# A change to a kernel

A Trainium2 kernel in Tile for eight cores. Each change is traced through the code before it is run; then its result is given, and at the end why.

## The inputs

From the reference program:

~~~python
kernel_name = 'mk_seq_postln_d1_jaxref_r4_0c6e3d'
_drawn_inputs = setup_float32
def setup_float32(seed: int=0):
    np.random.seed(seed)
    _w = jnp.asarray
    def _L0_attn_setup():
        import jax, jax.numpy as jnp
        import numpy as np
        import math
        DIM = 256
        HEADS = 16
        HEAD_DIM = DIM // HEADS
        B, N = (1, 1024)
        key = jax.random.key(0)
        k1, k2, k3, k4 = jax.random.split(key, 4)
        content = jax.random.normal(k1, (B, N, DIM), dtype=jnp.float32)
        Wq = jnp.eye(DIM, dtype=jnp.float32) + 0.02 * jax.random.normal(k2, (DIM, DIM), dtype=jnp.float32)
        Wk = jnp.eye(DIM, dtype=jnp.float32) + 0.02 * jax.random.normal(k3, (DIM, DIM), dtype=jnp.float32)
        Wv = jnp.eye(DIM, dtype=jnp.float32) + 0.02 * jax.random.normal(k4, (DIM, DIM), dtype=jnp.float32)
        return {'content': content, 'Wq': Wq, 'Wk': Wk, 'Wv': Wv}
    _L0_attn_in = _L0_attn_setup()
    def _L0_ffn_setup():
        import jax, jax.numpy as jnp
        import numpy as np
        import math
        DMODEL = 256
        DFF = 1024
        NUM_EXPERTS = 8
        TOPK = 2
        CAP_FACTOR = 1.25
        EPS = 1.1920929e-07
        def _trunc_normal(key, shape, fan_in, scale=1.0):
            std = scale * (1.0 / fan_in) ** 0.5
            return jax.random.truncated_normal(key, -2.0, 2.0, shape, jnp.float32) * std
        key = jax.random.key(0)
        ks = jax.random.split(key, 5)
        return {'x': jax.random.normal(ks[0], (2, 512, DMODEL), jnp.float32), 'router_weight': _trunc_normal(ks[1], (NUM_EXPERTS, DMODEL), DMODEL), 'ff_pre_act_weight': _trunc_normal(ks[2], (NUM_EXPERTS, DFF, DMODEL), DMODEL), 'gate_weight': _trunc_normal(ks[3], (NUM_EXPERTS, DFF, DMODEL), DMODEL), 'ff_post_act_weight': _trunc_normal(ks[4], (NUM_EXPERTS, DMODEL, DFF), DFF)}
    _L0_ffn_in = _L0_ffn_setup()
    _d = {'L0_attn_content': _L0_attn_in['content'], 'L0_attn_Wq': _L0_attn_in['Wq'], 'L0_attn_Wk': _L0_attn_in['Wk'], 'L0_attn_Wv': _L0_attn_in['Wv'], 'L0_ffn_router_weight': _L0_ffn_in['router_weight'], 'L0_ffn_ff_pre_act_weight': _L0_ffn_in['ff_pre_act_weight'], 'L0_ffn_gate_weight': _L0_ffn_in['gate_weight'], 'L0_ffn_ff_post_act_weight': _L0_ffn_in['ff_post_act_weight']}
    _x0 = _d['L0_attn_content']
    _d['L0_attn_content'] = jax.random.normal(jax.random.fold_in(jax.random.key(0), 1), (2, 2048, 256), dtype=_x0.dtype)
    del _x0
    return _d
def setup_float32(seed=0):
    import zlib
    import numpy as np
    out = dict(_drawn_inputs(seed))
    spreads = {}
    factors = {}
    for name, (base, spread) in spreads.items():
        noise = np.random.default_rng([zlib.crc32(name.encode()), seed]).standard_normal(out[name].shape)
        drawn = base * np.exp(spread * noise) if base else spread * noise
        out[name] = jnp.asarray(drawn.astype(out[name].dtype))
    for name, factor in factors.items():
        out[name] = (out[name] * factor).astype(out[name].dtype)
    return out
def setup_inputs():
    return {k: jnp.asarray(v).astype(jnp.bfloat16) for k, v in setup_float32(0).items()}
~~~

## The kernel

This version passes the check below. Parts that the changes do not touch are left out, as marked.

~~~python
import ml_dtypes
import numpy as np
import concourse.bass as bass
import concourse.tile as tile
from concourse import mybir
AF = mybir.ActivationFunctionType
ALU = mybir.AluOpType
AX = mybir.AxisListType
F32 = mybir.dt.float32
BF16 = mybir.dt.bfloat16
I32 = mybir.dt.int32
U32 = mybir.dt.uint32
N = 2048
D = 256
NH = 16
HD = 16
E = 8
DFF = 1024
NQ = 512
CHUNKS = (256, 256)
SLOTS = {256: 104, 128: 64}
W = 104
CF = 204
SHIFT = 50.0
LIM = 120.0
REC_MAX = 1e30
CAP = 1280.0
EPS_LN = 1e-5
EPS = 1.1920929e-07
GROUPS = [list(range(8))]
def input_shard_spec():
    e = (("core_a", "core_b", "hbm"), None, None)
    return {
        "L0_attn_content": ("core_a", None, None),
        "L0_ffn_ff_pre_act_weight": e,
        "L0_ffn_gate_weight": e,
        "L0_ffn_ff_post_act_weight": e,
    }
def _consts():
    cb = np.zeros((128, 512 + W), np.float32)
    cb[:, 0:128] = np.eye(128)
    cb[:, 128:256] = np.triu(np.ones((128, 128)), 1)
    cb[:, 256:384] = 1.0
    cb[:, 384:384 + W] = np.arange(1, W + 1)[None]
    cb[:, 384 + W:] = np.kron(np.eye(4), np.ones((32, 32)))
    cf = np.zeros((128, CF), np.float32)
    cf[:, 0:128] = np.eye(128)
    cf[:, 128:136] = np.arange(8)[None]
    for h in range(4):
        cf[32 * h + 16, 136] = 1.0
        for i in range(17):
            cf[32 * h + i, 144 + 17 * (h // 2) + i] = 1.0
        cf[32 * h:32 * h + 32, 178 + h % 2] = 1.0
        cf[32 * h + 16, 180 + h % 2] = -4 * SHIFT
    cf[:, 185:193] = CAP
    k = np.arange(128)[:, None]
    i = np.arange(32)[None]
    mk = np.stack([(k <= 4 * i + c) for c in range(4)]).astype(np.float32)
    b = ml_dtypes.bfloat16
    cq = np.zeros((8, 128, 8), np.float32)
    for c in range(8):
        for t in range(4):
            cq[c, :, t] = 4 * (128 * t + np.arange(128)) + c % 4
            cq[c, :, 4 + t] = cq[c, :, t] + 2048 * (c // 4)
    return cb.astype(b), cf, mk.astype(b), cq
def kernel(tc, ins, outs):
    nc = tc.nc
# ... lines 68 to 75 left out
    with ExitStack() as st:
        cst = st.enter_context(tc.sbuf_pool(name="cst", bufs=1))
        sb = st.enter_context(tc.sbuf_pool(name="sb", bufs=1))
        early_st = ExitStack()
        early = early_st.enter_context(tc.sbuf_pool(name="early", bufs=1))
# ... lines 81 to 85 left out
        def psum(name):
            return pM.tile([128, 512], F32, name=name, tag="m")
        def psum_b(name):
            return pM.tile([128, 1024], BF16, name=name, tag="m")
        ET = mybir.EngineType
        man0 = tc.manual_schedule(engines={ET.PE, ET.Activation, ET.DVE, ET.Pool, ET.SP})
        man0.__enter__()
        cb = cst.tile([128, 512 + W], BF16, name="cb")
        cf = cst.tile([128, CF], F32, name="cf")
        mk = cst.tile([128, 32], BF16, name="mk")
        xn = early.tile([128, 16, D], BF16, name="xn")
        xq = sb.tile([128, 4, D], BF16, name="xq")
        wn = {k: cst.tile([128, 2, D], BF16, name="wn" + k) for k in "qkv"}
        def load_x(eng, a):
            eng.dma_start(out=xn[:, 4 * a:4 * a + 4, :],
                          in_=content[0, 512 * a:512 * a + 512, :].rearrange("(t p) d -> p t d", p=128))
        def load_wn(eng, k):
            eng.dma_start(out=wn[k][:], in_=ins["L0_attn_W" + k].rearrange("(t p) d -> p t d", p=128))
# ... lines 104 to 112 left out
        nc.sync.dma_start(out=mk[:], in_=mk_d[bass.ds(pid % 4, 1)].rearrange("o p i -> (o p) i"))
        nc.gpsimd.dma_start(out=cf[:], in_=cf_d[:])
        load_x(nc.sync, 2)
        load_x(nc.sync, 3)
        rw = cst.tile([8, D], BF16, name="rw")
        nc.gpsimd.dma_start(out=rw[:], in_=ins["L0_ffn_router_weight"][:, :])
        idb = cb[:, 0:128]
        utri = cb[:, 128:256]
        ones = cb[:, 256:384]
        iota1 = cb[:, 384:384 + W]
        idf = cf[:, 0:128]
        iota8 = cf[:, 128:136]
        kbias = cf[:, 136:137]
        limit = cf[0:1, 185:197]
        blk = cb[:, 384 + W:512 + W]
        sel2 = cf[:, 178:180]
        NSS = 8
        ss = cst.tile([128, NSS, 2], F32, name="ss")
        kmx = cst.tile([128, 4], F32, name="kmx")
        kq = cst.tile([128, 4], F32, name="kq")
        qmx = cst.tile([128, 8], F32, name="qmx")
        prod = cst.tile([128, NSS], BF16, name="prod")
        recs = cst.tile([128, 64], F32, name="recs")
        wp = {k: cst.tile([128, 2, 4, 4, 32], BF16, name="wp" + k) for k in "kq"}
        for k in "kq":
            nc.vector.memset(wp[k][:], 0.0)
        warm = cst.tile([128, 1], F32, name="warm")
        nc.vector.memset(warm[:], 0.0)
        nc.scalar.activation(warm[:], warm[:], AF.Exp)
        def pad_w(k):
            nc.vector.tensor_copy(wp[k][:, :, :, :, 0:HD], wn[k][:].rearrange("p t (g h e) -> p t g h e", g=4, h=4))
        vaug = sb.tile([128, 16, NH, HD + 1], BF16, name="vaug")
        nc.gpsimd.memset(vaug[:, :, :, HD:HD + 1], 1.0)
        v0 = cst.tile([128, 32], BF16, name="v0")
        nc.gpsimd.memset(v0[:], 0.0)
        nc.gpsimd.memset(v0[:, HD:HD + 1], 1.0)
        zz = cst.tile([128, 512], BF16, name="zz")
        nc.vector.memset(zz[:], 0.0)
        xT = early.tile([128, 2, N], BF16, name="xT")
        xqT = early.tile([128, 2, NQ], BF16, name="xqT")
        def xpose(src, dst, t0, nt=4, mid=lambda: None):
            ps = psum_b("xt_ps")
            pv = ps[:, 0:256 * nt].rearrange("p (k t c) -> p k t c", k=2, t=nt)
            for t in range(nt):
                for k in range(2):
                    nc.tensor.transpose(pv[:, k, t, :], src[:, t0 + t, 128 * k:128 * k + 128], idb)
            mid()
            nc.vector.tensor_copy(dst[:, :, 128 * t0:128 * t0 + 128 * nt],
                                  ps[:, 0:256 * nt].rearrange("p (k n) -> p k n", k=2))
        KT = [sb.tile([128, N], BF16, name=f"KT{g}") for g in range(4)]
        QT = [[sb.tile([128, NQ], BF16, name=f"QT{a}{g}") for g in range(4)] for a in range(2)]
        def absmax(o, i):
            nc.vector.tensor_reduce(out=o, in_=i, op=ALU.max, axis=AX.X, apply_absolute_value=True)
        def bound(col, km, qm):
            nc.vector.tensor_tensor(out=prod[:, col:col + 1], in0=km, in1=qm, op=ALU.mult)
        def bound2(col):
            ps = psum("b_ps")
            nc.tensor.matmul(ps[:, 0:1], lhsT=blk, rhs=prod[:, col:col + 1], start=True, stop=True)
            nc.vector.scalar_tensor_tensor(out=ss[:, col, :], in0=ps[:, 0:1].broadcast_to([128, 2]), scalar=4 * LIM, in1=sel2,
                                           op0=ALU.is_le, op1=ALU.mult)
        def proj_q(g, c0=0, n=NQ):
            ps = psum("q_ps")
            for k in range(2):
                nc.tensor.matmul(ps[:, 0:n], lhsT=wp["q"][:, k, g].rearrange("p h e -> p (h e)"), rhs=xqT[:, k, c0:c0 + n],
                                 start=(k == 0), stop=(k == 1))
            absmax(qmx[:, 0:1], ps[:, 0:n])
            return ps
        def evac_q(ps, g, col, c0=0, n=NQ, act=False):
            for a in range(2):
                if a and act:
                    nc.scalar.activation(QT[a][g][:, c0:c0 + n], ps[:, 0:n], AF.Identity, scale=ss[:, col, a:a + 1],
                                         bias=cf[:, 180 + a:181 + a])
                else:
                    nc.vector.tensor_scalar(out=QT[a][g][:, c0:c0 + n], in0=ps[:, 0:n], scalar1=ss[:, col, a:a + 1],
                                            scalar2=cf[:, 180 + a:181 + a], op0=ALU.mult, op1=ALU.add)
        def proj_k(g, a, col=None):
            ps = psum("k_ps")
            sl = slice(512 * a, 512 * a + 512)
            for k in range(2):
                nc.tensor.matmul(ps[:], lhsT=wp["k"][:, k, g].rearrange("p h e -> p (h e)"), rhs=xT[:, k, sl],
                                 start=(k == 0), stop=(k == 1))
            absmax(kmx[:, a:a + 1], ps[:])
            if col is not None:
                bound(col, kmx[:, a:a + 1], q0)
            return ps
        def evac_k(ps, g, a, col=None, act=False):
            sl = slice(512 * a, 512 * a + 512)
            if col is not None:
                f = sb.tile([128, 1], F32, name="kfac", tag="kfac", bufs=2)
                nc.vector.tensor_tensor(out=f[:], in0=ss[:, col, 0:1], in1=ss[:, col, 1:2], op=ALU.add)
                if act:
                    nc.scalar.activation(KT[g][:, sl], ps[:], AF.Identity, bias=kbias, scale=f[:, 0:1])
                else:
                    nc.vector.tensor_scalar(out=KT[g][:, sl], in0=ps[:], scalar1=f[:, 0:1], scalar2=kbias, op0=ALU.mult, op1=ALU.add)
            elif act:
                nc.scalar.activation(KT[g][:, sl], ps[:], AF.Identity, bias=kbias)
            else:
                nc.vector.tensor_scalar(out=KT[g][:, sl], in0=ps[:], scalar1=kbias, scalar2=None, op0=ALU.add)
        def kmax(g):
            nc.vector.tensor_reduce(out=kq[:, g:g + 1], in_=kmx[:], op=ALU.max, axis=AX.X)
        q0 = cst.tile([128, 1], F32, name="q0")
        def proj_v(kp):
            ps = psum("v_ps")
            for t in range(2):
                kt = 2 * kp + t
                for k in range(2):
                    nc.tensor.matmul(ps[:, D * t:D * t + D], lhsT=xT[:, k, 128 * kt:128 * kt + 128],
                                     rhs=wn["v"][:, k, :], start=(k == 0), stop=(k == 1))
            nc.vector.tensor_copy(vaug[:, 2 * kp:2 * kp + 2, :, 0:HD],
                                  ps[:].rearrange("p (t h e) -> p t h e", t=2, h=NH))
        mine = early.tile([128, 6144], BF16, name="mine")
        every = sb.tile([128, 8, 6144], BF16, name="every")
        def load_w():
            tl = []
            for nm in ("ff_pre_act", "gate"):
                t = early.tile([128, 8, D], BF16, name="wl" + nm)
                nc.sync.dma_start(out=t[:], in_=ins[f"L0_ffn_{nm}_weight"][0].rearrange("(t p) d -> p t d", p=128))
                tl.append(t)
            t = early.tile([128, 2, DFF], BF16, name="wpost")
            nc.sync.dma_start(out=t[:], in_=ins["L0_ffn_ff_post_act_weight"][0].rearrange("(t p) d -> p t d", p=128))
            tl.append(t)
            return tl
        def weight_steps(pre, gate, post):
            for m, t in enumerate((pre, gate)):
                for k in range(2):
                    ps = psum_b("w_ps")
                    for a in range(8):
                        nc.tensor.transpose(ps[:, 128 * a:128 * a + 128], t[:, a, 128 * k:128 * k + 128], idb)
                    nc.vector.tensor_copy(mine[:, 2048 * m + 1024 * k:2048 * m + 1024 * k + 1024], ps[:])
                    yield 1024
            for a2 in range(2):
                ps = psum_b("w_ps")
                pv = ps[:].rearrange("p (a k c) -> p a k c", a=4, k=2)
                for a in range(4):
                    for k in range(2):
                        nc.tensor.transpose(pv[:, a, k, :], post[:, k, 128 * (4 * a2 + a):128 * (4 * a2 + a) + 128], idb)
                nc.vector.tensor_copy(mine[:, 4096 + 1024 * a2:4096 + 1024 * a2 + 1024], ps[:])
                yield 1024
            with tc.collective(replica_groups=GROUPS, shared_outs=[every[:]], sems=1) as cc:
                (recv,) = cc.sems
                inc = cc.remote_dma_broadcast_einops(every[:], mine[:], remote_sem=recv, repeat="R p f -> S p R f")
                cc.wait_inc(recv, inc, acquire=[every[:]])
            yield 1
# ... lines 256 to 258 left out
        rwf = cst.tile([8, D], F32, name="rwf")
        rwT = cst.tile([128, 2, 8], BF16, name="rwT")
        def router_w():
            ps = psum("rw_ps")
            for k in range(2):
                nc.tensor.transpose(ps[:, 8 * k:8 * k + 8], rwf[:, 128 * k:128 * k + 128], idf[0:8, 0:8])
            nc.vector.tensor_copy(rwT[:].rearrange("p k e -> p (k e)"), ps[:, 0:16])
        class Background:
            def __init__(self):
                self.gens = []
                self.idle = 0
                self.credit = 0
                self.light = False
                self.hook = 0
                self.later = []
                self.done = set()
            def step(self):
                while self.gens:
                    try:
                        return next(self.gens[0])
                    except StopIteration:
                        self.gens.pop(0)
                return None
            def ensure(self, key):
                while key not in self.done:
                    assert self.step() is not None, key
            def run(self, budget):
                self.hook += 1
                if budget:
                    due = [f for h, f in self.later if h <= self.hook]
                    self.later = [(h, f) for h, f in self.later if h > self.hook]
                    for f in due:
                        budget -= f() or 0
# ... lines 292 to 310 left out
            def flush_later(self):
                for _, f in self.later:
                    f()
                self.later = []
        bg = Background()
        NCHK = len(CHUNKS)
        C0 = [sum(CHUNKS[:j]) for j in range(NCHK)]
        Z = [sb.tile([128, CHUNKS[j] // 128, D], F32, name=f"z{j}") for j in range(NCHK)]
        cur = {}
        y_acc = pY.tile([128, 2, 256], F32, name="y")
        nc.vector.memset(y_acc[:], 0.0)
        def emit_qk(j, g, u, a):
            ch = CHUNKS[j]
            s_ = pS.tile([128, 2, 2, ch], F32, name="s", tag="s")
            for b in range(2):
                kt = 2 * u + b
                for i in range(2):
                    r = 64 * i
                    nc.tensor.matmul(s_[:, i, b, :], lhsT=KT[g][r:r + 64, 128 * kt:128 * kt + 128],
                                     rhs=QT[a][g][r:r + 64, C0[j]:C0[j] + ch], start=True, stop=True,
                                     skip_group_check=True)
            return s_
        def emit_exp(j, s_):
            p = sb.tile([128, 2, 2, CHUNKS[j]], BF16, name="p", tag="p", bufs=5)
            nc.scalar.activation(p[:], s_[:], AF.Exp, scale=0.25)
            return p
        def emit_mask(j, u, p):
            pms = {}
            for b in range(2):
                lo = 32 * (2 * u + b) - C0[j]
                if 0 <= lo < CHUNKS[j]:
                    pm = sb.tile([128, 2, 32], BF16, name="pm", tag="pm", bufs=8)
                    nc.vector.tensor_tensor(out=pm[:], in0=p[:, :, b, lo:lo + 32],
                                            in1=mk[:].unsqueeze(1).broadcast_to([128, 2, 32]), op=ALU.mult)
                    pms[b] = pm
            return pms
# ... lines 347 to 364 left out
        def emit_mixed(j, g, u, a, pms):
            y = y_acc
            for b in pms:
                lo = 32 * (2 * u + b) - C0[j]
                for i in range(2):
                    r = 32 * (2 * i + b)
                    nc.tensor.matmul(y[r:r + HD, a, lo:lo + 32], lhsT=vaug[:, 2 * u + b, 4 * g + a + 2 * i, 0:HD],
                                     rhs=pms[b][:, i, :], start=False, stop=False, tile_position=(0, r),
                                     skip_group_check=True)
        def emit_quad_end(j, g):
            ch, nt = CHUNKS[j], CHUNKS[j] // 128
            y = y_acc
            ys = sb.tile([128, 2, ch], F32, name="ys", tag="ys", bufs=1)
            nc.vector.tensor_copy(ys[:], y[:, :, 0:ch])
            def rest():
# ... lines 380 to 384 left out
                yt = sb.tile([128, nt, 4, HD + 1], F32, name="yt", tag="yt", bufs=2)
                pair = ptv.rearrange("p t a (i b e) -> p t a i b e", i=2, b=2)
                even = sb.tile([128, nt, 4, HD + 1], F32, name="yte", tag="yte", bufs=2)
# ... lines 388 to 398 left out
                nc.vector.tensor_tensor(out=zs.rearrange("p t (h e) -> p t h e", h=4), in0=yt[:, :, :, 0:HD],
                                        in1=rec.broadcast_to([128, nt, 4, HD]), op=ALU.mult)
                t0 = C0[j] // 128
                nc.vector.tensor_tensor(out=zs, in0=zs, in1=xq[:, t0:t0 + nt, 64 * g:64 * g + 64], op=ALU.add)
                return 1000
            return rest
        def layernorm(z, nt, outs_, j, tail=False):
            mv = mp.tile([128, nt, 2], F32, name="mv", tag=f"mv{j}", bufs=2)
            stt = mp.tile([128, nt, 6], F32, name="stt", tag=f"stt{j}", bufs=2)
# ... lines 408 to 412 left out
            v = mp.tile([128, nt], F32, name="lnv", tag=f"lnv{j}", bufs=2)
            nc.vector.tensor_scalar(out=v[:], in0=mv[:, :, 1], scalar1=EPS_LN, scalar2=None, op0=ALU.add)
            sh = mp.tile([128, nt], I32, name="lnsh", tag=f"lnsh{j}", bufs=2)
            nc.vector.tensor_scalar(out=sh[:], in0=v[:].bitcast(I32), scalar1=1, scalar2=None, op0=ALU.logical_shift_right)
            y = mp.tile([128, nt], F32, name="lny", tag=f"lny{j}", bufs=2)
            nc.vector.tensor_scalar(out=y[:].bitcast(I32), in0=sh[:], scalar1=-1.0, scalar2=float(0x5F1FFFF9),
                                    op0=ALU.mult, op1=ALU.add)
            for it, (c1, c2) in enumerate(((-0.703952253, 1.68191391), (-0.5, 1.5))):
                a = mp.tile([128, nt], F32, name="lna", tag=f"lna{j}", bufs=2)
                nc.vector.tensor_tensor(out=a[:], in0=y[:], in1=y[:], op=ALU.mult)
                b = mp.tile([128, nt], F32, name="lnb", tag=f"lnb{j}", bufs=2)
                nc.vector.scalar_tensor_tensor(out=b[:], in0=a[:], scalar=c1, in1=v[:], op0=ALU.mult, op1=ALU.mult)
                y2 = mp.tile([128, nt], F32, name="lny", tag=f"lny{j}", bufs=2)
# ... lines 426 to 429 left out
            if tail:
                nb = mp.tile([128, nt], F32, name="lnn", tag=f"lnn{j}", bufs=2)
                nc.vector.scalar_tensor_tensor(out=nb[:], in0=mv[:, :, 0], scalar=-1.0, in1=y[:], op0=ALU.mult, op1=ALU.mult)
            for o in outs_:
                for t in range(nt):
                    if tail and t % 2:
                        nc.scalar.activation(o[:, t, :], z[:, t, :], AF.Identity, bias=nb[:, t:t + 1], scale=y[:, t:t + 1])
                    else:
                        nc.vector.tensor_scalar(out=o[:, t, :], in0=z[:, t, :], scalar1=mv[:, t, 0:1], scalar2=y[:, t:t + 1],
                                                op0=ALU.subtract, op1=ALU.mult)
        tailp = {}
        routed = {}
        def flag_send():
            pay = mp.tile([128, 12], BF16, name="pay")
            cnt = mp.tile([128, 2, 8], F32, name="cnt")
            top = mp.tile([128, 4], F32, name="top")
            for j, (msk, posb) in routed.items():
                nc.vector.tensor_reduce(out=cnt[:, j, :], in_=msk[:].rearrange("p t e -> p e t"), op=ALU.add, axis=AX.X)
                nc.vector.tensor_reduce(out=top[:, j:j + 1], in_=posb[:].rearrange("p t e o -> p (t e o)"), op=ALU.max, axis=AX.X)
            nc.vector.tensor_reduce(out=top[:, 2:3], in_=recs[:], op=ALU.max, axis=AX.X)
            nc.vector.tensor_reduce(out=top[:, 3:4], in_=ss[:].rearrange("p n a -> p (n a)"), op=ALU.add, axis=AX.X)
            nc.vector.tensor_tensor(out=pay[:, 0:8], in0=cnt[:, 0, :], in1=cnt[:, 1, :], op=ALU.add)
            nc.vector.tensor_scalar(out=pay[:, 8:10], in0=top[:, 0:2], scalar1=float(W), scalar2=None, op0=ALU.is_gt)
            nc.vector.tensor_scalar(out=pay[:, 10:11], in0=top[:, 2:3], scalar1=REC_MAX, scalar2=None, op0=ALU.is_gt)
            nc.vector.tensor_scalar(out=pay[:, 11:12], in0=top[:, 3:4], scalar1=NSS - 0.5, scalar2=None, op0=ALU.is_lt)
            pall = mp.tile([128, 8, 12], BF16, name="pall")
            with tc.collective(replica_groups=GROUPS, shared_outs=[pall[:]], sems=1) as cc:
                inc = cc.remote_dma_broadcast_einops(pall[:], pay[:], remote_sem=cc.sems[0], repeat="R p f -> S p R f")
                cc.wait_inc(cc.sems[0], inc, acquire=[pall[:]])
            state["pall"] = pall
        def flag_calc():
            ps = psum("f_ps")
            nc.tensor.matmul(ps[0:1, 0:96], lhsT=ones[:, 0:1], rhs=state["pall"][:].rearrange("p r f -> p (r f)"),
                             start=True, stop=True)
            tot = mp.tile([1, 12], F32, name="tot")
            nc.vector.tensor_reduce(out=tot[:], in_=ps[0:1, 0:96].rearrange("p (r f) -> p f r", r=8), op=ALU.add, axis=AX.X)
            nc.vector.tensor_tensor(out=tot[:], in0=tot[:], in1=limit, op=ALU.is_gt)
            fl = mp.tile([1, 1], I32, name="fl")
            nc.vector.tensor_reduce(out=fl[:], in_=tot[:], op=ALU.max, axis=AX.X)
            state["flag"] = fl
            return 100
        state = {}
        FFN = 1
        def moe(j, A):
# ... lines 474 to 476 left out
            def bank(name):
                return tailp["p"].tile([128, 512], F32, name=name, tag="t") if "p" in tailp and name in ("g_ps", "p_ps", "gp_ps") else psum(name)
            def bank_b(name):
                return psum_b(name)
            def evac(o, i, act=True):
                if "p" in tailp and act:
                    nc.scalar.copy(o, i)
                else:
                    nc.vector.tensor_copy(o, i)
            def T(shape, dt, name, bufs=1):
                tag = {"z2": "x1T", "GW": "G", "x1l": "ob"}.get(name, name)
                shared = tag in ("GWT", "eo", "h", "th", "u", "ob", "x1T")
                return mp.tile(shape, dt, name=f"{name}_{j}", tag=f"{tag}{ch if shared else 'j%d' % j}", bufs=bufs)
# ... lines 490 to 494 left out
            if A > 2:
                nc.scalar.copy(x1b, x1[:])
                nc.vector.tensor_tensor(out=x1l[:], in0=x1[:], in1=x1b, op=ALU.subtract)
                yield -1
            else:
                nc.gpsimd.tensor_copy(x1b, x1[:])
                nc.gpsimd.tensor_tensor(out=x1l[:], in0=x1[:], in1=x1b, op=ALU.subtract)
                yield -3
            x1T = T([128, 2, nt, 2, 128], BF16, "x1T")
            ps = bank_b("x1t_ps")
            pv = ps[:, 0:nt * 512].rearrange("p (s t k c) -> p s t k c", s=2, t=nt, k=2)
            for s_, src in enumerate((x1b, x1l)):
                for t in range(nt):
                    for k in range(2):
                        nc.tensor.transpose(pv[:, s_, t, k, :], src[:, t, 128 * k:128 * k + 128], idb)
            evac(x1T[:], pv)
            yield -2
# ... lines 512 to 520 left out
            for t in range(nt):
                nc.vector.max(out=srt[:, t, :], in_=lg[:, t, :])
            df = T([128, nt, 8], F32, "df")
            nc.vector.tensor_tensor(out=df[:], in0=srt[:], in1=srt[:, :, 0:1].broadcast_to([128, nt, 8]), op=ALU.subtract)
# ... lines 525 to 538 left out
            for t in range(nt):
                nc.tensor.matmul(pp[:, 8 * t:8 * t + 8], lhsT=utri, rhs=msk[:, t, :], start=True, stop=(t == 0))
                for t2 in range(t):
                    nc.tensor.matmul(pp[:, 8 * t:8 * t + 8], lhsT=ones, rhs=msk[:, t2, :], start=False, stop=(t2 == t - 1))
# ... lines 543 to 566 left out
            G = T([128, nt, 8, Wc], BF16, "G")
# ... lines 568 to 586 left out
            XE = T([128, 2, 8, Wc], BF16, "XE")
# ... lines 588 to 596 left out
            GWT = T([Wc, nt, 8, 128], BF16, "GWT")
            GW = T([128, nt, 8, Wc], BF16, "GW")
            def gw_build(t, e0):
                for e in range(e0, e0 + 4):
                    nc.gpsimd.tensor_scalar(out=GW[:, t, e, :], in0=iota1[:, 0:Wc], scalar1=pos[:, t, e:e + 1],
                                            scalar2=wt[:, t, e:e + 1], op0=ALU.is_equal, op1=ALU.mult)
            def gw_t(t):
                ps = bank_b("gw_ps")
                for e in range(8):
                    nc.tensor.transpose(ps[0:Wc, 128 * e:128 * e + 128], GW[:, t, e, :], idb)
                evac(GWT[:, t].rearrange("p e c -> p (e c)"), ps[0:Wc, :])
                return 1024
# ... lines 609 to 638 left out
            def post(e, hf):
                if hf == 0:
                    hs["op"] = bank("eo_ps")
                op, h = hs["op"], hs[e]
                for a in range(4 * hf, 4 * hf + 4):
                    nc.tensor.matmul(op[0:Wc, 0:D], lhsT=h[:, a, :], rhs=w_post[:, e, a, :], start=(a == 0), stop=(a == 7))
                if hf:
                    hs["n"] = e + 1
                    evac(eo[:, e, :], op[0:Wc, 0:D])
            cp = y_acc if A > 2 else None
            cdone = [0]
            def combine(upto):
                for e in range(cdone[0], upto):
                    for t in range(nt):
                        nc.tensor.matmul(cp[:, t, :], lhsT=GWT[:, t, e, :], rhs=eo[:, e, :], start=(e == 0 and t == 0),
                                         stop=(e == 7), skip_group_check=True)
                cdone[0] = upto
# ... lines 656 to 702 left out
            rc = mp.tile([128, nt, 8, D], BF16, name=f"rc{j}", tag=f"rc{ch}", bufs=1)
            store(j, ob, rc, nt)
            yield 1
        def slow():
            def ptail(name):
                return tailp["p"].tile([128, 512], F32, name=name, tag="t")
            def run(gen):
                for _ in gen:
                    pass
            T = lambda shape, dt, name, bufs=1: mp.tile(shape, dt, name="s_" + name, bufs=bufs)
# ... lines 713 to 723 left out
            cm = ap.tile([128, N], BF16, name="cm")
            for t in range(4):
# ... lines 726 to 729 left out
                for h in range(NH):
# ... lines 731 to 741 left out
                    p = ap.tile([128, N], BF16, name="p", bufs=2)
# ... lines 743 to 750 left out
                    pt = ap.tile([128, 16, 128], BF16, name="pt", bufs=2)
# ... lines 752 to 821 left out
            wd = nc.dram_tensor("weights_by_expert", [8, 8, NQ], F32)
# ... lines 823 to 827 left out
            with tc.sbuf_pool(name="slow_rank", bufs=1) as rp:
                for hf in range(2):
                    for t in range(4):
                        before = rp.tile([128, 4, 512], BF16, name="before")
# ... lines 832 to 834 left out
                        for e in range(8):
                            wb = rp.tile([128, 4, 512], F32, name="wb", bufs=2)
                            nc.sync.dma_start(out=wb[:], in_=wd[e, 4 * hf:4 * hf + 4, :].partition_broadcast(128))
                            tie = rp.tile([128, 4, 512], BF16, name="tie")
# ... lines 839 to 842 left out
                            nc.vector.tensor_reduce(out=rank[:, hf, t, e:e + 1], in_=tie[:].rearrange("p r i -> p (r i)"),
                                                    op=ALU.add, axis=AX.X)
            kw = T([128, 4, 8], F32, "kw")
            nc.vector.tensor_tensor(out=kw[:], in0=rank[:, 0], in1=rank[:, 1], op=ALU.add)
            nc.vector.scalar_tensor_tensor(out=kw[:], in0=kw[:], scalar=CAP, in1=wt[:], op0=ALU.is_lt, op1=ALU.mult)
            ws = T([128, 4, 1], F32, "ws")
            nc.vector.tensor_reduce(out=ws[:], in_=kw[:], op=ALU.add, axis=AX.X)
            nc.vector.tensor_scalar(out=ws[:], in0=ws[:], scalar1=EPS, scalar2=None, op0=ALU.max)
            nc.vector.reciprocal(ws[:], ws[:])
            nc.vector.tensor_tensor(out=kw[:], in0=kw[:], in1=ws[:].broadcast_to([128, 4, 8]), op=ALU.mult)
            with tc.sbuf_pool(name="slow_ffn", bufs=1) as fp:
                for e in range(8):
                    h = fp.tile([128, 8, 512], BF16, name="h", bufs=2)
                    for a in range(8):
                        gp, pp = ptail("sl_g"), ptail("sl_p")
                        for dst, w_ in ((gp, w_gate), (pp, w_pre)):
                            for k in range(2):
                                nc.tensor.matmul(dst[:], lhsT=w_[:, e, k, 128 * a:128 * a + 128],
                                                 rhs=xt2[:, k].rearrange("p t c -> p (t c)"), start=(k == 0), stop=(k == 1))
                        th = fp.tile([128, 512], BF16, name="th", bufs=2)
# ... lines 863 to 872 left out
            with tc.sbuf_pool(name="slow_out", bufs=1) as op_:
                for j in range(2):
                    ob = op_.tile([128, 2, D], BF16, name="ob", bufs=2)
                    run(layernorm(Z[j], 2, [ob], j))
                    rc = op_.tile([128, 2, 8, D], BF16, name="rc", bufs=2)
                    store(j, ob, rc, 2)
        def store(j, ob, rc, nt):
            with tc.collective(replica_groups=GROUPS, shared_outs=[rc[:]], sems=nt) as cc:
                for t in range(nt):
                    inc = cc.remote_dma_broadcast_einops(rc[:, t], ob[:, t], remote_sem=cc.sems[t], repeat="R p f -> S p R f")
                for t in range(nt):
                    cc.wait_inc(cc.sems[t], inc, acquire=[rc[:, t]])
            for t in range(nt):
                for b in range(2):
                    dst = out[b].rearrange("(t p c) d -> t p c d", p=128, c=4)[C0[j] // 128 + t]
                    nc.sync.dma_start(out=dst, in_=rc[:, t, 4 * b:4 * b + 4, :])
        def startup():
            wps = psum("warm_ps")
            for _ in range(6):
                nc.tensor.matmul(wps[:], lhsT=zz[:, 0:128], rhs=zz[:], start=True, stop=True)
            pad_w("k")
            xpose(xn, xT, 0)
            pad_w("q")
            xpose(xq, xqT, 0, 2)
            kp = proj_k(0, 0)
            evac_k(kp, 0, 0, act=True)
            bg.done.add(("k", 0, 0))
            qp = proj_q(0, 0, 256)
            nc.vector.tensor_copy(q0[:], qmx[:, 0:1])
            bound(0, kmx[:, 0:1], qmx[:, 0:1])
            xpose(xn, xT, 4, mid=lambda: (bound2(0), evac_q(qp, 0, 0, 0, 256, act=True)))
        def prologue():
            kps = {}
            for what in "k1 v0 K1 v1 x2 v2 k2 x3 K2 v3 k3 K3".split():
                i = int(what[1])
                if what[0] == "x":
                    xpose(xn, xT, 4 * i)
                elif what[0] == "v":
                    proj_v(i)
                    bg.done.add(("v", i))
                elif what[0] == "k":
                    kps[i] = proj_k(0, i, col=i)
                else:
                    bound2(i)
                    evac_k(kps[i], 0, i, col=i)
                    bg.done.add(("k", 0, i))
                    yield 1
                    continue
                yield 1024
            kmax(0)
            nc.vector.tensor_copy(rwf[:], rw[:])
            xpose(xq, xqT, 2, 2)
            yield 512
            wts = load_w()
            for g in range(1, 4):
                for a in range(4):
                    kp = proj_k(g, a)
                    evac_k(kp, g, a)
                    yield 1024
                kmax(g)
                qp = proj_q(g)
                bound(4 + g, kq[:, g:g + 1], qmx[:, 0:1])
                yield 1024
                bound2(4 + g)
                evac_q(qp, g, 4 + g)
                bg.done.add(("q", g))
                yield 1
                if g == 1:
                    qp = proj_q(0, 256, 256)
                    bound(4, kq[:, 0:1], qmx[:, 0:1])
                    yield 512
                    bound2(4)
                    evac_q(qp, 0, 4, 256, 256)
                    yield 1
                    yield from weight_steps(*wts)
            for i in range(4, 8):
                proj_v(i)
                bg.done.add(("v", i))
                yield 1024
            router_w()
            yield 64
        def open_mp():
            nonlocal mp
            if mp is None:
                while bg.step() is not None:
                    pass
                early_st.close()
                mp = mp_st.enter_context(tc.sbuf_pool(name="mp", bufs=1, reuse_waits="tile"))
        startup()
        man0.__exit__(None, None, None)
        man = tc.manual_schedule(engines={ET.PE, ET.Activation, ET.DVE})
        man.__enter__()
        mp = None
        bg.gens.append(prologue())
        units = []
        for j in range(NCHK):
            diag = sorted({(32 * 0 + C0[j] + 32 * i) // 64 for i in range(CHUNKS[j] // 32)})
            order = diag + [u for u in range(8) if u not in diag]
            for g in range(4):
                for ui, u in enumerate(order):
                    for a in range(2):
                        units.append((j, g, u, a, ui == 0 and a == 0, ui == 7 and a == 1))
        ptile, masks = {}, {}
        L = len(units)
        def do_pv(ms):
# ... lines 978 to 981 left out
            for m in ms:
                j, g, u, a, first, last = units[m]
                if j == 0 and g == 0 and u < 4:
                    bg.ensure(("v", u))
                if first:
                    do_mixed(keep=ms[ms.index(m):], only=m)
# ... lines 988 to 990 left out
            do_mixed(keep=ms)
            if not masks:
                quad_end()
        def do_mixed(keep=(), only=L):
            for m in sorted(masks):
                if m < only and (m not in keep or not masks[m]):
                    j, g, u, a, first, last = units[m]
                    emit_mixed(j, g, u, a, masks.pop(m))
        def quad_end():
            if "last" not in cur or not cur["last"][2]:
                return
            j, g, last, m = cur.pop("last")
            rest = emit_quad_end(j, g)
            if m == L - 1:
                rest()
                return
            bg.later.append((bg.hook + 2, rest))
            if g == 3:
                def start_moe():
                    open_mp()
                    bg.gens.append(moe(j, 2))
                bg.later.append((bg.hook + 3, start_moe))
        for n in range(L + 2):
            s_ = None
            if n < L:
                ahead = units[min(n + 2, L - 1)]
                if ahead[0] == 0 and n:
                    bg.ensure(("k", 0, ahead[2] // 2) if ahead[1] == 0 else ("q", ahead[1]))
                j, g, u, a, first, last = units[n]
                s_ = emit_qk(j, g, u, a)
            if n % 2:
                do_pv((n - 3, n - 2))
            if n < 10:
                bg.run(1000)
            elif n < 64:
                bg.run(640)
            elif n < L:
                bg.run(1500 * (1 - n % 2))
            if n < L:
                ptile[n] = emit_exp(j, s_)
        do_mixed()
        quad_end()
        bg.flush_later()
        ps_st.close()
        tailp["p"] = st.enter_context(tc.psum_pool(name="pT", bufs=4, reuse_waits="tile"))
        last = moe(NCHK - 1, 4)
        for quota in (0, 0, 5, 2, 1, 1, 1) + (2,) * 99:
            c = next(last)
            if c == FFN:
                break
            while quota > 0 and state.get(NCHK - 2) != "combined":
                c = bg.step()
                if c is None:
                    break
                quota -= 1
        while state.get(NCHK - 2) != "combined":
            bg.step()
        for c in last:
            bg.step()
        man.__exit__(None, None, None)
        rv = nc.values_load(state["flag"][0:1, 0:1], min_val=0, max_val=1)
        mp_st.close()
        with tc.If(rv > 0):
            with tc.sbuf_pool(name="slow", bufs=1) as mp:
                slow()
~~~

## The check

Each version is built for the chip and then run in the instruction-level simulator with its race detector on. The run must end, and the outputs must be finite and agree with the reference within bounds. A version can fail by a data race, a semaphore race, a deadlock, NaN or inf, wrong values, a read of memory that it has not written, or a refusal by the build. The simulator fills memory that was never written with NaN and refuses most reads of bytes that still belong to an earlier tile. Tile gives a tile its slot at its first write; tiles of one tag take their slots in the order in which the code first writes them, while other ready work may be reordered; a deadlock over slots is found when the kernel is built.

## Change 1, to the kernel above

~~~diff
--- before.py
+++ after.py
@@ -20,9 +20,10 @@
 CHUNKS = (256, 256)
 SLOTS = {256: 104, 128: 64}
 W = 104
-CF = 204
-SHIFT = 50.0
-LIM = 120.0
+CF = 208
+SHIFT = 65.0
+LIM = 140.0
+CLAMP = 5.9
 REC_MAX = 1e30
 CAP = 1280.0
 EPS_LN = 1e-5
@@ -53,6 +54,15 @@
         cf[32 * h:32 * h + 32, 178 + h % 2] = 1.0
         cf[32 * h + 16, 180 + h % 2] = -4 * SHIFT
     cf[:, 185:193] = CAP
+    cf[:, 184] = CLAMP
+    cf[:, 199] = -CLAMP
+    for h in range(4):
+        a = h % 2
+        cf[32 * h:32 * h + 16, 200 + 2 * a] = CLAMP
+        cf[32 * h:32 * h + 16, 201 + 2 * a] = -CLAMP
+        cf[32 * h + 16, 200 + 2 * a:202 + 2 * a] = -4 * SHIFT
+        cf[32 * h + 16, 184] = 1e9
+        cf[32 * h + 16, 199] = 1.0
     k = np.arange(128)[:, None]
     i = np.arange(32)[None]
     mk = np.stack([(k <= 4 * i + c) for c in range(4)]).astype(np.float32)
@@ -123,10 +133,10 @@
         idf = cf[:, 0:128]
         iota8 = cf[:, 128:136]
         kbias = cf[:, 136:137]
-        limit = cf[0:1, 185:197]
+        limit = cf[0:1, 185:199]
         blk = cb[:, 384 + W:512 + W]
         sel2 = cf[:, 178:180]
-        NSS = 8
+        NSS = 3
         ss = cst.tile([128, NSS, 2], F32, name="ss")
         kmx = cst.tile([128, 4], F32, name="kmx")
         kq = cst.tile([128, 4], F32, name="kq")
@@ -150,13 +160,12 @@
         nc.vector.memset(zz[:], 0.0)
         xT = early.tile([128, 2, N], BF16, name="xT")
         xqT = early.tile([128, 2, NQ], BF16, name="xqT")
-        def xpose(src, dst, t0, nt=4, mid=lambda: None):
+        def xpose(src, dst, t0, nt=4):
             ps = psum_b("xt_ps")
             pv = ps[:, 0:256 * nt].rearrange("p (k t c) -> p k t c", k=2, t=nt)
             for t in range(nt):
                 for k in range(2):
                     nc.tensor.transpose(pv[:, k, t, :], src[:, t0 + t, 128 * k:128 * k + 128], idb)
-            mid()
             nc.vector.tensor_copy(dst[:, :, 128 * t0:128 * t0 + 128 * nt],
                                   ps[:, 0:256 * nt].rearrange("p (k n) -> p k n", k=2))
         KT = [sb.tile([128, N], BF16, name=f"KT{g}") for g in range(4)]
@@ -175,42 +184,46 @@
             for k in range(2):
                 nc.tensor.matmul(ps[:, 0:n], lhsT=wp["q"][:, k, g].rearrange("p h e -> p (h e)"), rhs=xqT[:, k, c0:c0 + n],
                                  start=(k == 0), stop=(k == 1))
-            absmax(qmx[:, 0:1], ps[:, 0:n])
-            return ps
-        def evac_q(ps, g, col, c0=0, n=NQ, act=False):
+            if g == 0:
+                for a in range(2):
+                    nc.vector.tensor_scalar(out=QT[a][g][:, c0:c0 + n], in0=ps[:, 0:n], scalar1=cf[:, 200 + 2 * a:201 + 2 * a],
+                                            scalar2=cf[:, 201 + 2 * a:202 + 2 * a], op0=ALU.min, op1=ALU.max)
+                return
+            qs = sb.tile([128, NQ], BF16, name="qs", tag="qs")
+            nc.vector.tensor_copy(qs[:], ps[:])
+            absmax(qmx[:, 0:1], qs[:])
+            bound(g - 1, kq[:, g:g + 1], qmx[:, 0:1])
+            return qs
+        def fin_q(g, qs):
             for a in range(2):
-                if a and act:
-                    nc.scalar.activation(QT[a][g][:, c0:c0 + n], ps[:, 0:n], AF.Identity, scale=ss[:, col, a:a + 1],
-                                         bias=cf[:, 180 + a:181 + a])
-                else:
-                    nc.vector.tensor_scalar(out=QT[a][g][:, c0:c0 + n], in0=ps[:, 0:n], scalar1=ss[:, col, a:a + 1],
-                                            scalar2=cf[:, 180 + a:181 + a], op0=ALU.mult, op1=ALU.add)
-        def proj_k(g, a, col=None):
+                nc.gpsimd.tensor_scalar(out=QT[a][g][:], in0=qs[:], scalar1=ss[:, g - 1, a:a + 1],
+                                        scalar2=cf[:, 180 + a:181 + a], op0=ALU.mult, op1=ALU.add)
+        def proj_k(g, a):
             ps = psum("k_ps")
             sl = slice(512 * a, 512 * a + 512)
             for k in range(2):
                 nc.tensor.matmul(ps[:], lhsT=wp["k"][:, k, g].rearrange("p h e -> p (h e)"), rhs=xT[:, k, sl],
                                  start=(k == 0), stop=(k == 1))
-            absmax(kmx[:, a:a + 1], ps[:])
-            if col is not None:
-                bound(col, kmx[:, a:a + 1], q0)
-            return ps
-        def evac_k(ps, g, a, col=None, act=False):
-            sl = slice(512 * a, 512 * a + 512)
-            if col is not None:
-                f = sb.tile([128, 1], F32, name="kfac", tag="kfac", bufs=2)
-                nc.vector.tensor_tensor(out=f[:], in0=ss[:, col, 0:1], in1=ss[:, col, 1:2], op=ALU.add)
-                if act:
-                    nc.scalar.activation(KT[g][:, sl], ps[:], AF.Identity, bias=kbias, scale=f[:, 0:1])
-                else:
-                    nc.vector.tensor_scalar(out=KT[g][:, sl], in0=ps[:], scalar1=f[:, 0:1], scalar2=kbias, op0=ALU.mult, op1=ALU.add)
-            elif act:
-                nc.scalar.activation(KT[g][:, sl], ps[:], AF.Identity, bias=kbias)
+            if g == 0:
+                nc.vector.tensor_scalar(out=KT[g][:, sl], in0=ps[:], scalar1=CLAMP, scalar2=cf[:, 199:200],
+                                        op0=ALU.min, op1=ALU.max)
             else:
                 nc.vector.tensor_scalar(out=KT[g][:, sl], in0=ps[:], scalar1=kbias, scalar2=None, op0=ALU.add)
+        def absmax_k(g, a):
+            absmax(kmx[:, a:a + 1], KT[g][:, 512 * a:512 * a + 512])
         def kmax(g):
             nc.vector.tensor_reduce(out=kq[:, g:g + 1], in_=kmx[:], op=ALU.max, axis=AX.X)
-        q0 = cst.tile([128, 1], F32, name="q0")
+        def clamped():
+            for a in range(2):
+                absmax(qmx[:, a:a + 1], QT[a][0][:])
+                yield -1
+            for a in range(4):
+                absmax_k(0, a)
+                yield -1
+            nc.vector.tensor_reduce(out=kq[:, 0:1], in_=kmx[:], op=ALU.max, axis=AX.X)
+            nc.vector.tensor_reduce(out=qmx[:, 2:3], in_=qmx[:, 0:2], op=ALU.max, axis=AX.X)
+            nc.vector.tensor_tensor(out=kq[:, 0:1], in0=kq[:, 0:1], in1=qmx[:, 2:3], op=ALU.max)
+            yield -1
         def proj_v(kp):
             ps = psum("v_ps")
             for t in range(2):
@@ -440,7 +453,8 @@
         tailp = {}
         routed = {}
         def flag_send():
-            pay = mp.tile([128, 12], BF16, name="pay")
+            pay = mp.tile([128, 14], BF16, name="pay")
+            nc.vector.memset(pay[:, 13:14], 0.0)
             cnt = mp.tile([128, 2, 8], F32, name="cnt")
             top = mp.tile([128, 4], F32, name="top")
             for j, (msk, posb) in routed.items():
@@ -448,21 +462,22 @@
                 nc.vector.tensor_reduce(out=top[:, j:j + 1], in_=posb[:].rearrange("p t e o -> p (t e o)"), op=ALU.max, axis=AX.X)
             nc.vector.tensor_reduce(out=top[:, 2:3], in_=recs[:], op=ALU.max, axis=AX.X)
             nc.vector.tensor_reduce(out=top[:, 3:4], in_=ss[:].rearrange("p n a -> p (n a)"), op=ALU.add, axis=AX.X)
+            nc.vector.tensor_scalar(out=pay[:, 12:13], in0=kq[:, 0:1], scalar1=cf[:, 184:185], scalar2=None, op0=ALU.is_ge)
             nc.vector.tensor_tensor(out=pay[:, 0:8], in0=cnt[:, 0, :], in1=cnt[:, 1, :], op=ALU.add)
             nc.vector.tensor_scalar(out=pay[:, 8:10], in0=top[:, 0:2], scalar1=float(W), scalar2=None, op0=ALU.is_gt)
             nc.vector.tensor_scalar(out=pay[:, 10:11], in0=top[:, 2:3], scalar1=REC_MAX, scalar2=None, op0=ALU.is_gt)
             nc.vector.tensor_scalar(out=pay[:, 11:12], in0=top[:, 3:4], scalar1=NSS - 0.5, scalar2=None, op0=ALU.is_lt)
-            pall = mp.tile([128, 8, 12], BF16, name="pall")
+            pall = mp.tile([128, 8, 14], BF16, name="pall")
             with tc.collective(replica_groups=GROUPS, shared_outs=[pall[:]], sems=1) as cc:
                 inc = cc.remote_dma_broadcast_einops(pall[:], pay[:], remote_sem=cc.sems[0], repeat="R p f -> S p R f")
                 cc.wait_inc(cc.sems[0], inc, acquire=[pall[:]])
             state["pall"] = pall
         def flag_calc():
             ps = psum("f_ps")
-            nc.tensor.matmul(ps[0:1, 0:96], lhsT=ones[:, 0:1], rhs=state["pall"][:].rearrange("p r f -> p (r f)"),
+            nc.tensor.matmul(ps[0:1, 0:112], lhsT=ones[:, 0:1], rhs=state["pall"][:].rearrange("p r f -> p (r f)"),
                              start=True, stop=True)
-            tot = mp.tile([1, 12], F32, name="tot")
-            nc.vector.tensor_reduce(out=tot[:], in_=ps[0:1, 0:96].rearrange("p (r f) -> p f r", r=8), op=ALU.add, axis=AX.X)
+            tot = mp.tile([1, 14], F32, name="tot")
+            nc.vector.tensor_reduce(out=tot[:], in_=ps[0:1, 0:112].rearrange("p (r f) -> p f r", r=8), op=ALU.add, axis=AX.X)
             nc.vector.tensor_tensor(out=tot[:], in0=tot[:], in1=limit, op=ALU.is_gt)
             fl = mp.tile([1, 1], I32, name="fl")
             nc.vector.tensor_reduce(out=fl[:], in_=tot[:], op=ALU.max, axis=AX.X)
@@ -894,56 +909,42 @@
             xpose(xn, xT, 0)
             pad_w("q")
             xpose(xq, xqT, 0, 2)
-            kp = proj_k(0, 0)
-            evac_k(kp, 0, 0, act=True)
+            proj_k(0, 0)
             bg.done.add(("k", 0, 0))
-            qp = proj_q(0, 0, 256)
-            nc.vector.tensor_copy(q0[:], qmx[:, 0:1])
-            bound(0, kmx[:, 0:1], qmx[:, 0:1])
-            xpose(xn, xT, 4, mid=lambda: (bound2(0), evac_q(qp, 0, 0, 0, 256, act=True)))
+            proj_q(0, 0, 256)
+            xpose(xn, xT, 4)
         def prologue():
-            kps = {}
-            for what in "k1 v0 K1 v1 x2 v2 k2 x3 K2 v3 k3 K3".split():
+            for what in "k1 v0 v1 x2 v2 k2 x3 v3 k3".split():
                 i = int(what[1])
                 if what[0] == "x":
                     xpose(xn, xT, 4 * i)
                 elif what[0] == "v":
                     proj_v(i)
                     bg.done.add(("v", i))
-                elif what[0] == "k":
-                    kps[i] = proj_k(0, i, col=i)
                 else:
-                    bound2(i)
-                    evac_k(kps[i], 0, i, col=i)
+                    proj_k(0, i)
                     bg.done.add(("k", 0, i))
-                    yield 1
-                    continue
                 yield 1024
-            kmax(0)
             nc.vector.tensor_copy(rwf[:], rw[:])
             xpose(xq, xqT, 2, 2)
             yield 512
             wts = load_w()
             for g in range(1, 4):
                 for a in range(4):
-                    kp = proj_k(g, a)
-                    evac_k(kp, g, a)
+                    proj_k(g, a)
                     yield 1024
+                    absmax_k(g, a)
                 kmax(g)
-                qp = proj_q(g)
-                bound(4 + g, kq[:, g:g + 1], qmx[:, 0:1])
+                qs = proj_q(g)
                 yield 1024
-                bound2(4 + g)
-                evac_q(qp, g, 4 + g)
+                if g == 1:
+                    proj_q(0, 256, 256)
+                    yield 512
+                bound2(g - 1)
+                fin_q(g, qs)
                 bg.done.add(("q", g))
                 yield 1
                 if g == 1:
-                    qp = proj_q(0, 256, 256)
-                    bound(4, kq[:, 0:1], qmx[:, 0:1])
-                    yield 512
-                    bound2(4)
-                    evac_q(qp, 0, 4, 256, 256)
-                    yield 1
                     yield from weight_steps(*wts)
             for i in range(4, 8):
                 proj_v(i)
@@ -1009,6 +1010,9 @@
                 def start_moe():
                     open_mp()
                     bg.gens.append(moe(j, 2))
+                    cl = clamped()
+                    for i in range(7):
+                        bg.later.append((bg.hook + 8 + 4 * i, lambda: next(cl) + 1))
                 bg.later.append((bg.hook + 3, start_moe))
         for n in range(L + 2):
             s_ = None
~~~

### Trace

1. Hunks in order.
 - Constants: `CF = 208`, `SHIFT = 65.0`, `LIM = 140.0`, new `CLAMP = 5.9`.
 - `_consts`: new columns 184, 199 and 200 to 203 of `cf`.
 - `limit` becomes 14 wide, and `NSS` goes from 8 to 3, which shrinks `ss` and `prod`.
 - `xpose` loses `mid`.
 - `proj_q`: group 0 clamps PSUM into `QT`; other groups go through the new `qs` tile (tag "qs", pool `sb`), and `fin_q` runs on GpSimd.
 - `proj_k` evacuates itself; `absmax_k`, `clamped` are new; `evac_k`, `evac_q`, `q0`, `kfac` go.
 - `flag_send`/`flag_calc`: 12 becomes 14 columns, 96 becomes 112.
 - `startup` and `prologue` are reordered.
 - `start_moe` queues seven `clamped` steps.

2. Do the columns of `cf` collide? The 144 block ends at 144+17+16 = 177, then come 178 to 181. `CAP` fills 185 to 192. Column 184 is outside `limit`, and 199 is outside `cf[0:1, 185:199]`, which ends at 198. Columns 193 to 198 stay zero. Columns 200 to 203 lie below 208. `limit` is thus eight CAPs and six zeros, matching 8 counts and 6 flags.

3. Are the clamped operands right in each row? `wp` is zero past `HD`, so projection rows 16 to 31 of each head are 0.
 - K, rows 0 to 15: min 5.9, max -5.9. Row 16: max(min(0, 5.9), 1.0) = 1.0, the old bias. Rows 17 to 31: max(0, -5.9) = 0.
 - Q, parity a equal to h%2: rows 0 to 15 are clamped at ±5.9. Row 16 has both bounds -260, giving -260. Rows 17 to 31 have both bounds 0.
 - Q, other parity: columns are 0, so min(x, 0) then max 0 gives 0, which is the old `ss`×0.
 The value 260 is a multiple of 2 and exact in bf16 between 256 and 512. Exp sees qk/4 - 65 as intended.

4. Can exp overflow or underflow? bf16(5.9) is 5.90625; 16×34.88/4 is about 139.5, less 65 gives 74.5. Times 2048 keys adds 7.6, about 82.1, under fp32's 88. For other groups 140-65 = 75 behaves alike. For the drawn data, scores have a spread near 1, and a token's score with itself is about 4. Denominators near e^-61 or above give reciprocals of at most about 1e26 to 1e27, below `REC_MAX` 1e30. No subnormals arise at these sizes.

5. Does the data hit the clamp and alter values? Projections have standard deviation about sqrt(1 + 256×0.0004) = 1.05. The limit is 5.6 deviations; 262144 group 0 elements have an expected maximum near 5. Clamping is very unlikely, and a hit sets the flag: bf16(5.9) = 5.90625 satisfies `is_ge` 5.9. Then `slow()` recomputes from the stored `QT` and `KT`, clamped values included.

6. Does the flag's test misfire at row 16? `kq[:, 0:1]` there is max(1, 260) = 260, while `cf[32h+16, 184]` is 1e9. Elsewhere the threshold is 5.9. No false flag.

7. Is `kq[:, 0:1]` written before `flag_send` reads it, now that `kmax(0)` has gone? The only writer is `clamped`, in its last step. `start_moe` runs when `quad_end` handles j=0, g=3, near n = 67 of L = 128, queueing steps at hook+8, +12, ... +32. These land before 128, and `bg.flush_later()` empties the list anyway. `flag_send` reads `cnt[:, 1, :]`, filled only from `routed[1]`, hence from `moe(1, 4)`, created after `flush_later`. The call's line is left out, but that data need puts it later. Closed by order of emission.

8. Does the generator run out? It has 2 + 4 + 1 = 7 yields, and the loop queues 7 calls. `next(cl) + 1` is 0, so `budget -= f() or 0` is unharmed. `run` replaces `self.later` before calling the due functions, so appends made inside `start_moe` survive.

9. Do `kmx` and `qmx` still serve groups 1 to 3 when `clamped` rewrites them? `open_mp` drains the prologue first, with `while bg.step() is not None`. All `kmax` and `bound` reads come earlier in DVE order. `qmx[:, 0:2]` is fully written before its reduction. Both halves of `QT[a][0]` exist: columns 0 to 255 from `startup`, 256 to 511 from the g==1 branch.

10. `ss` columns: `bound(g - 1, ...)` and `bound2(g - 1)` for g = 1, 2, 3 fill 0, 1, 2, so no column is unwritten. The sum per partition is 3, and `NSS - 0.5` is 2.5: no flag. Row 16 contributes kq 1 × qmx 0 = 0 to the bound.

11. Is GpSimd legal in `fin_q`? `qs`, `ss`, `cf` and `QT` are SBUF; no PSUM operand appears. Two F32 pointer scalars share a dtype. `gw_build` runs the same instruction kind. Row 16: 0×ss + (-260) at its parity, 0 at the other.

12. Does the single `qs` slot jam? For g=1, DVE writes `qs`, PE and DVE run `bound2(0)`, and Pool reads `qs` in `fin_q`. For g=2 the DVE copy waits on that Pool read, whose inputs (`ss[:, 0]`, `qs`) were issued earlier on DVE. No cycle arises. Group 0's call between them returns before touching `qs`. The readers in `emit_qk` come after `ensure(("q", g))`, so the Pool write precedes in emission and Tile orders it.

13. Startup dependencies: unit 0 needs `KT[0]` columns 0 to 255 and `QT[a][0]` 0 to 255; both are written by `proj_k(0, 0)` and `proj_q(0, 0, 256)`. Later trips: n=3 looks ahead to unit 5, u=2, and ensures ("k",0,1); u=7 ensures ("k",0,3). Every `psum` tile is evacuated by DVE directly after its matmuls, so the "m" ring holds fewer open tiles than before.

14. Flags: `pay` columns 0 to 13 are all written, 13 by the memset. The matmul takes 8×14 = 112 columns, within one bank, and `tot` is [1, 14] against `limit` [1, 14].

15. Mixed scalars, `scalar1=CLAMP, scalar2=cf[:, 199:200]`: an fp32 immediate beside an F32 pointer. The Trainium skill's VectorE page allows a scalar to be either an immediate or a [P, 1] operand, and restricts dtype only between two pointers.

16. Space: printed `sb` is about 154240 bytes with `qs`, `early` 43008, `cst` about 12400, together about 209650 against about 212,800 usable. Some lines of `rest` are unprinted, so the total cannot be closed from the print. Net growth is about 1 KiB, less the removed `kfac` and shrunk `ss`. This remains the residual risk, along with `mp`, which grows by tens of bytes.

17. No fault follows from the printed lines. The riskiest new access is the read of `kq[:, 0:1]` in `flag_send`, closed by `bg.flush_later()` ahead of `last = moe(NCHK - 1, 4)`. The forecast is a pass, with SBUF space as the leading doubt.

Verdict before the run: it passes the check (chance of passing: 80 in 100).

### Result

The version passed the check.

## Why change 1 passed

A near version read memory that it had not written, or went out of bounds:

~~~text
concourse.bass_interp.WorkerFailure: Worker process crashed during simulation: 1 (exit code 1), 2 (exit code 1), 3 (exit code 1), 4 (exit code 1), 5 (exit code 1), 6 (exit code 1), 7 (exit code 1), 8 (exit code 1)
Worker 1 raised RuntimeError: Attempt to read data for sbuf tensor ss_137 (id: 15) accessed memory that's partially uninitialized
(The other workers' errors are in this exception's `raised`, and on stderr.)
~~~

From that version to this one:

~~~diff
--- before.py
+++ after.py
@@ -137,5 +137,5 @@
         blk = cb[:, 384 + W:512 + W]
         sel2 = cf[:, 178:180]
-        NSS = 4
+        NSS = 3
         ss = cst.tile([128, NSS, 2], F32, name="ss")
         kmx = cst.tile([128, 4], F32, name="kmx")
@@ -193,9 +193,9 @@
             nc.vector.tensor_copy(qs[:], ps[:])
             absmax(qmx[:, 0:1], qs[:])
-            bound(g, kq[:, g:g + 1], qmx[:, 0:1])
+            bound(g - 1, kq[:, g:g + 1], qmx[:, 0:1])
             return qs
         def fin_q(g, qs):
             for a in range(2):
-                nc.gpsimd.tensor_scalar(out=QT[a][g][:], in0=qs[:], scalar1=ss[:, g, a:a + 1],
+                nc.gpsimd.tensor_scalar(out=QT[a][g][:], in0=qs[:], scalar1=ss[:, g - 1, a:a + 1],
                                         scalar2=cf[:, 180 + a:181 + a], op0=ALU.mult, op1=ALU.add)
         def proj_k(g, a):
@@ -941,5 +941,5 @@
                     proj_q(0, 256, 256)
                     yield 512
-                bound2(g)
+                bound2(g - 1)
                 fin_q(g, qs)
                 bg.done.add(("q", g))
@@ -1011,5 +1011,7 @@
                     open_mp()
                     bg.gens.append(moe(j, 2))
-                    bg.gens.append(clamped())
+                    cl = clamped()
+                    for i in range(7):
+                        bg.later.append((bg.hook + 8 + 4 * i, lambda: next(cl) + 1))
                 bg.later.append((bg.hook + 3, start_moe))
         for n in range(L + 2):
~~~

The place most likely to break is the validity sum in `flag_send`, `in_=ss[:].rearrange("p n a -> p (n a)")`, which reads every column of `ss`. Once group 0 is clamped, only groups 1 to 3 call `bound2`, so three columns get written. Here `NSS = 3`, with `bound(g - 1, ...)`, `bound2(g - 1)` and `ss[:, g - 1, a:a + 1]`, makes those columns 0, 1 and 2. Each `bound2` writes both entries on all 128 partitions, so the reduction reads only written bytes, and a sound run sums to 3, above `NSS - 0.5` = 2.5.

The near version kept `NSS = 4` and indexed by `g`. Columns 1 to 3 were written, column 0 never. Its message, "sbuf tensor ss_137 ... partially uninitialized", names the tensor but not the reader. That reduction must fail there: it covers column 0 and always runs, since the flag loaded by `nc.values_load` comes from it, while `fin_q` reads only columns 1 to 3, each after its `bound2`. The deciding rule, that a reduction's read of never-written memory stops the run, comes from the message and the check's description.

The diff's last hunk does not touch `ss`. It moves the steps that write `kq[:, 0:1]`, and the new read of that column stays behind them: the seven queued `clamped` steps are emptied at the latest by `bg.flush_later()`, ahead of `last = moe(NCHK - 1, 4)`.

On a chip. No chip run of this version is shown, and a pass in the simulator leaves that open.

The trace in hindsight. The deciding step is 10: columns 0, 1 and 2 are all filled and sum to 3 against 2.5.

Step 7 is false in "`start_moe` runs when `quad_end` handles j=0, g=3, near n = 67". It is queued at `bg.hook + 3`. If `quad_end` comes at n = 65, hook 68 falls on n = 67, whose budget is 0, so it runs at n = 68. The clamped steps then fall at hooks 77 to 101, still before 128.

Step 5's "262144 group 0 elements" covers K alone; with Q it is 524288.

Step 2's "6 flags" are five flags, columns 8 to 12 of `pay`, and the zero column 13.

Step 13's "Every `psum` tile is evacuated by DVE directly after its matmuls" is too wide: no printed line reads `warm_ps`, and in the tail `evac` copies `eo_ps` with `nc.scalar.copy`. The change touches neither.

Step 7 rested on the unprinted call of `flag_send` and the unprinted filling of `routed`. Step 16's sums recount correctly. The pass settles its space doubt for the build, and agrees with step 12's "No cycle arises".

To carry over. When a change drops some writers of a tile that a later reduction reads whole, list the columns still written and compare them with the tile's declared size and the threshold derived from it.
